# A change to a kernel

A Trainium2 kernel in Tile for eight cores. Each change is traced through the code before it is run; then its result is given, and at the end why.

## The reference

~~~python
import numpy as np
import jax
import jax.numpy as jnp
def _softmax(x, axis=-1):
    return jax.nn.softmax(x, axis=axis)
def _gelu(x):
    return jax.nn.gelu(x, approximate=True)
def _silu(x):
    return jax.nn.silu(x)
def _sigmoid(x):
    return jax.nn.sigmoid(x)
def _layernorm(x, axis=-1, eps=1e-05):
    m = jnp.mean(x, axis=axis, keepdims=True)
    v = jnp.var(x, axis=axis, keepdims=True)
    return (x - m) / jnp.sqrt(v + eps)
def _scatter_add(tgt, idx, src, axis=0):
    return tgt.at[idx].add(src)
def _segment_sum(src, seg, n):
    return jax.ops.segment_sum(src, seg, n)
kernel_name = 'mk_seq_postln_d1_jaxref_r8_26aad3'
def setup_float32(seed: int=0):
    np.random.seed(seed)
    _w = jnp.asarray
    def _L0_attn_setup():
        import jax, jax.numpy as jnp
        import numpy as np
        import math
        NUM_HEADS = 8
        D_HEAD = 128
        DEPTH = 1
        LAMBDA_INIT = 0.8 - 0.6 * math.exp(-0.3 * DEPTH)
        EPS = 1e-05
        key = jax.random.key(0)
        ks = jax.random.split(key, 10)
        B, N, D = (2, 256, 128)
        s = 0.02
        return {'X': jax.random.normal(ks[0], (B, N, D), jnp.float32), 'Wq': jax.random.normal(ks[1], (2 * D_HEAD * NUM_HEADS, D), jnp.float32) * s, 'Wk': jax.random.normal(ks[2], (2 * D_HEAD * NUM_HEADS, D), jnp.float32) * s, 'Wv': jax.random.normal(ks[3], (2 * D_HEAD * NUM_HEADS, D), jnp.float32) * s, 'Wo': jax.random.normal(ks[4], (D, 2 * D_HEAD * NUM_HEADS), jnp.float32) * s, 'lambda_q1': jax.random.normal(ks[5], (NUM_HEADS, D_HEAD), jnp.float32) * 0.1, 'lambda_k1': jax.random.normal(ks[6], (NUM_HEADS, D_HEAD), jnp.float32) * 0.1, 'lambda_q2': jax.random.normal(ks[7], (NUM_HEADS, D_HEAD), jnp.float32) * 0.1, 'lambda_k2': jax.random.normal(ks[8], (NUM_HEADS, D_HEAD), jnp.float32) * 0.1, 'rms_scale': jnp.ones((2 * D_HEAD,), jnp.float32)}
    _L0_attn_in = _L0_attn_setup()
    def _L0_ffn_setup():
        import jax, jax.numpy as jnp
        import numpy as np
        NUM_EXPERTS = 8
        EXPERT_CAPACITY = 2.0
        key = jax.random.key(0)
        k1, k2, k3, k4 = jax.random.split(key, 4)
        B, T, C, H, E = (4, 512, 128, 512, NUM_EXPERTS)
        x = jax.random.normal(k1, (B, T, C), jnp.float32)
        gate_w = jax.random.normal(k2, (C, E), jnp.float32) * 0.02
        w1 = jax.random.normal(k3, (E, C, H), jnp.float32) * 0.02
        w2 = jax.random.normal(k4, (E, H, C), jnp.float32) * 0.02
        return {'x': x, 'gate_w': gate_w, 'w1': w1, 'w2': w2}
    _L0_ffn_in = _L0_ffn_setup()
    _d = {'L0_attn_X': _L0_attn_in['X'], 'L0_attn_Wq': _L0_attn_in['Wq'], 'L0_attn_Wk': _L0_attn_in['Wk'], 'L0_attn_Wv': _L0_attn_in['Wv'], 'L0_attn_Wo': _L0_attn_in['Wo'], 'L0_attn_lambda_q1': _L0_attn_in['lambda_q1'], 'L0_attn_lambda_k1': _L0_attn_in['lambda_k1'], 'L0_attn_lambda_q2': _L0_attn_in['lambda_q2'], 'L0_attn_lambda_k2': _L0_attn_in['lambda_k2'], 'L0_attn_rms_scale': _L0_attn_in['rms_scale'], 'L0_ffn_gate_w': _L0_ffn_in['gate_w'], 'L0_ffn_w1': _L0_ffn_in['w1'], 'L0_ffn_w2': _L0_ffn_in['w2']}
    _x0 = _d['L0_attn_X']
    _d['L0_attn_X'] = jax.random.normal(jax.random.fold_in(jax.random.key(0), 1), (2, 1024, 128), dtype=_x0.dtype)
    del _x0
    return _d
def reference_float32(L0_attn_X, L0_attn_Wq, L0_attn_Wk, L0_attn_Wv, L0_attn_Wo, L0_attn_lambda_q1, L0_attn_lambda_k1, L0_attn_lambda_q2, L0_attn_lambda_k2, L0_attn_rms_scale, L0_ffn_gate_w, L0_ffn_w1, L0_ffn_w2):
    def _L0_attn_ref(X, Wq, Wk, Wv, Wo, lambda_q1, lambda_k1, lambda_q2, lambda_k2, rms_scale):
        import jax, jax.numpy as jnp
        import numpy as np
        import math
        NUM_HEADS = 8
        D_HEAD = 128
        DEPTH = 1
        LAMBDA_INIT = 0.8 - 0.6 * math.exp(-0.3 * DEPTH)
        EPS = 1e-05
        B, N, D = X.shape
        H, dh = (NUM_HEADS, D_HEAD)
        def proj(W):
            y = jnp.einsum('bnd,ed->bne', X, W)
            return y.reshape(B, N, H, 2 * dh).transpose(0, 2, 1, 3)
        Q = proj(Wq)
        K = proj(Wk)
        V = proj(Wv)
        Q1, Q2 = (Q[..., :dh], Q[..., dh:])
        K1, K2 = (K[..., :dh], K[..., dh:])
        lam1 = jnp.exp(jnp.sum(lambda_q1 * lambda_k1, axis=-1))
        lam2 = jnp.exp(jnp.sum(lambda_q2 * lambda_k2, axis=-1))
        lam = (lam1 - lam2 + LAMBDA_INIT)[None, :, None, None]
        scaling = 1.0 / math.sqrt(dh)
        A1 = jnp.einsum('bhqd,bhkd->bhqk', Q1, K1) * scaling
        A2 = jnp.einsum('bhqd,bhkd->bhqk', Q2, K2) * scaling
        attn = jax.nn.softmax(A1, axis=-1) - lam * jax.nn.softmax(A2, axis=-1)
        O = jnp.einsum('bhqk,bhkd->bhqd', attn, V)
        rms = jnp.sqrt(jnp.mean(O * O, axis=-1, keepdims=True) + EPS)
        O = O / rms * rms_scale
        O = O * (1.0 - LAMBDA_INIT)
        O = O.transpose(0, 2, 1, 3).reshape(B, N, H * 2 * dh)
        return jnp.einsum('bne,de->bnd', O, Wo)
    def _L0_ffn_ref(x, gate_w, w1, w2):
        import jax, jax.numpy as jnp
        import numpy as np
        NUM_EXPERTS = 8
        EXPERT_CAPACITY = 2.0
        B, T, C = x.shape
        E = gate_w.shape[1]
        cap = int(EXPERT_CAPACITY * T / E)
        scores = jnp.einsum('BTC,CE->BTE', x, gate_w)
        probs = jax.nn.softmax(scores, axis=-1)
        probs_et = jnp.transpose(probs, (0, 2, 1))
        top_p, top_idx = jax.lax.top_k(probs_et, cap)
        xin = jnp.take_along_axis(x[:, None, :, :], top_idx[..., None], axis=2)
        h = jax.nn.gelu(jnp.einsum('BElC,ECH->BElH', xin, w1), approximate=False)
        y = jnp.einsum('BElH,EHC->BElC', h, w2)
        y = y * top_p[..., None]
        b_idx = jnp.arange(B)[:, None, None]
        out = jnp.zeros((B, T, C), x.dtype).at[b_idx, top_idx].add(y)
        return out
    x = L0_attn_X
    x = _layernorm(x + _L0_attn_ref(x, L0_attn_Wq, L0_attn_Wk, L0_attn_Wv, L0_attn_Wo, L0_attn_lambda_q1, L0_attn_lambda_k1, L0_attn_lambda_q2, L0_attn_lambda_k2, L0_attn_rms_scale), axis=-1)
    x = _layernorm(x + _L0_ffn_ref(x, L0_ffn_gate_w, L0_ffn_w1, L0_ffn_w2), axis=-1)
    return x
_drawn_inputs = setup_float32
def setup_float32(seed=0):
    import zlib
    import numpy as np
    out = dict(_drawn_inputs(seed))
    spreads = {'L0_attn_rms_scale': (1.0, 0.2)}
    factors = {'L0_attn_lambda_k2': 3.025, 'L0_ffn_gate_w': 5.373, 'L0_ffn_w1': 4.805, 'L0_ffn_w2': 4.739}
    for name, (base, spread) in spreads.items():
        noise = np.random.default_rng([zlib.crc32(name.encode()), seed]).standard_normal(out[name].shape)
        drawn = base * np.exp(spread * noise) if base else spread * noise
        out[name] = jnp.asarray(drawn.astype(out[name].dtype))
    for name, factor in factors.items():
        out[name] = (out[name] * factor).astype(out[name].dtype)
    return out
def setup_inputs():
    return {k: jnp.asarray(v).astype(jnp.bfloat16) for k, v in setup_float32(0).items()}
def reference(**inputs):
    out = reference_float32(**{k: v.astype(jnp.float32) for k, v in inputs.items()})
    return jax.tree.map(lambda v: v.astype(jnp.bfloat16), out)
~~~

## The kernel

This version passes the check below. Parts that the changes do not touch are left out, as marked.

~~~python
import math
import concourse.bass as bass
from concourse import mybir
from concourse.libnrt import PhysicalAddress, get_dma_mask_from_physical, logical_to_physical_core_id
from concourse.masks import make_identity
F32 = mybir.dt.float32
F16 = mybir.dt.float16
BF = mybir.dt.bfloat16
ALU = mybir.AluOpType
ACTF = mybir.ActivationFunctionType
ENG = mybir.EngineType
LAMBDA_INIT = 0.8 - 0.6 * math.exp(-0.3)
SCALE = 1.0 / math.sqrt(128.0)
EPS = 1e-5
GROUP = [list(range(8))]
ROUNDS = 4
CAND = 32
S_MIN = 1.0
S_MAX = 32768.0
WAYS = CAND + 1
def input_shard_spec():
    return {"L0_attn_X": ("core_a", None, None)}
def kernel(tc, ins, outs):
    nc = tc.nc
    with tc.manual_schedule(engines={ENG.PE, ENG.Activation, ENG.DVE, ENG.Pool, ENG.SP}):
        kernel_body(tc, nc, ins, outs)
def kernel_body(tc, nc, ins, outs):
    X = ins["L0_attn_X"]
    out = outs[0]
    with tc.sbuf_pool(name="cst", bufs=1) as cst, tc.sbuf_pool(name="work", bufs=3) as work:
        wqo = cst.tile([128, 2, 128], BF, name="wqo")
        wko = cst.tile([128, 2, 128], BF, name="wko")
        wvo = cst.tile([128, 2, 128], BF, name="wvo")
        woo = cst.tile([128, 128, 2], BF, name="woo")
        wq0 = cst.tile([128, 2, 128], BF, name="wq0")
        wk0 = cst.tile([128, 2, 128], BF, name="wk0")
        xk = cst.tile([128, 8, 128], BF, name="xk")
        w1 = cst.tile([128, 8, 512], BF, name="w1")
        w2 = cst.tile([128, 8, 4, 128], BF, name="w2")
        gw = cst.tile([128, 8], BF, name="gw")
        gs = cst.tile([128, 2], BF, name="gs")
        lam4 = cst.tile([8, 4, 128], BF, name="lam4")
        Wq, Wk, Wv, Wo = (ins["L0_attn_W" + c] for c in "qkvo")
        pairs = "(p j) d -> p j d"
        warm = cst.tile([128, 256], BF, name="warm")
        idb = cst.tile([128, 128], BF, name="idb")
# ... lines 47 to 50 left out
        make_identity(nc, idb[:])
        nc.scalar.preload_act_table_set("natural_log_exp_and_others")
        pid_sp = nc.sync.partition_id()
        pid_act = nc.scalar.partition_id()
        hrow = bass.ds(pid_sp * 256, 256)
        hrow_act = bass.ds(pid_act * 256, 256)
        nc.sync.dma_start(out=wqo[:], in_=Wq[hrow, :].rearrange(pairs, j=2))
        nc.sync.dma_start(out=wko[:], in_=Wk[hrow, :].rearrange(pairs, j=2))
        nc.scalar.dma_start(out=woo[:], in_=Wo[:, hrow_act].rearrange("d (p j) -> d p j", j=2))
        nc.scalar.dma_start(out=wvo[:], in_=Wv[hrow_act, :].rearrange(pairs, j=2))
        nc.gpsimd.dma_start(out=gw[:], in_=ins["L0_ffn_gate_w"][:, :])
        nc.gpsimd.dma_start(out=gs[:], in_=ins["L0_attn_rms_scale"].rearrange("(p j) -> p j", j=2))
        for i, n in enumerate(("lambda_q1", "lambda_k1", "lambda_q2", "lambda_k2")):
            nc.sync.dma_start(out=lam4[:, i], in_=ins["L0_attn_" + n][:, :])
        idf = cst.tile([128, 128], F32, name="idf")
        idh = cst.tile([128, 136], F16, name="idh")
        onesf = cst.tile([128, 128], F32, name="onesf")
        onesb = cst.tile([128, 128], BF, name="onesb")
        onesh = cst.tile([128, 128], F16, name="onesh")
        mhalf = cst.tile([128, 2], F32, name="mhalf")
        epst = cst.tile([128, 1], F32, name="epst")
        xk1 = cst.tile([128, 8, 130], BF, name="xk1")
        nc.vector.memset(onesb[:], 1.0)
        nc.vector.memset(onesf[:], 1.0)
        nc.vector.memset(onesh[:], 1.0)
        nc.vector.memset(mhalf[:], -0.5)
        nc.vector.memset(epst[:], EPS)
        nc.vector.memset(xk1[:, :, 128:130], 1.0)
        ci = cst.tile([128, CAND], mybir.dt.int32, name="ci")
        cio = cst.tile([128, ROUNDS, CAND], F32, name="cio")
        nc.vector.tensor_copy(idf[:], idb[:])
        nc.vector.tensor_copy(idh[:, 0:128], idb[:])
        nc.gpsimd.tensor_copy(xk1[:, 0:4, 0:128], xk[:, 0:4])
        nc.gpsimd.tensor_copy(xk1[:, 4:8, 0:128], xk[:, 4:8])
        nc.gpsimd.iota(ci[:], [[1, CAND]], base=1, channel_multiplier=0)
        for r in range(ROUNDS):
            nc.gpsimd.tensor_scalar(cio[:, r], ci[:], float(WAYS) ** -(r + 1), None, op0=ALU.mult)
        allo = cst.tile([128, 8, 256], BF, name="allo")
        nc.gpsimd.memset(allo[:], 0.0)
        xoT = cst.tile([128, 256], BF, name="xoT")
        xT = cst.tile([128, 8, 128], BF, name="xT")
        M0 = cst.tile([128, 256], F16, name="M0")
        ownM = cst.tile([128, 256], F16, name="ownM")
        ownG = cst.tile([128, 264], F16, name="ownG")
        allM = cst.tile([128, 8, 256], F16, name="allM")
        allG = cst.tile([128, 8, 264], F16, name="allG")
        QT = cst.tile([128, 8, 512], F16, name="QT")
        nlam = cst.tile([128, 8], F32, name="nlam")
        acc = cst.tile([128, 2, 136], F32, name="acc")
        gsf = cst.tile([128, 2], F32, name="gsf")
        gwc = cst.tile([128, 8], F32, name="gwc")
        gwl = cst.tile([128, 8], F16, name="gwl")
        woT = cst.tile([128, 2, 136], F16, name="woT")
        rall = cst.tile([128, 8, 2, 2], F32, name="rall")
        okc = cst.tile([128, 1], F32, name="okc")
        flag = cst.tile([1, 1], mybir.dt.int32, name="flag")
        pid = nc.vector.partition_id()
        own_t = bass.ds((pid % 4) * 2, 2)
        x1 = cst.tile([128, 2, 128], F32, name="x1")
        x1b = cst.tile([128, 2, 128], BF, name="x1b")
        x1T = cst.tile([128, 256], BF, name="x1T")
        p = cst.tile([128, 2, 8], F32, name="p")
        pall = cst.tile([128, 8, 16], F32, name="pall")
        pown = cst.tile([128, 8, 2], F32, name="pown")
        tall = cst.tile([128, 8, 2], F32, name="tall")
        wm = cst.tile([128, 2, 8], F32, name="wm")
        z = cst.tile([128, 2, 128], F32, name="z")
        fin = cst.tile([128, 2, 128], BF, name="fin")
        def gate_and_x1(mv, rstd, t, heat):
            mxn = work.tile([128, 2], F32, name="mxn")
            d = work.tile([128, 2, 8], F32, name="d")
            se = work.tile([128, 2], F32, name="se")
            pe = work.tile([128, 2, 8], F32, name="pe")
            rse = work.tile([128, 2], F32, name="rse")
            nc.vector.tensor_reduce(mxn[:], acc[:, :, 128:136], axis=mybir.AxisListType.X, op=ALU.max)
            nc.vector.tensor_tensor(
                d[:], acc[:, :, 128:136], mxn[:].unsqueeze(2).to_broadcast([128, 2, 8]), op=ALU.subtract
            )
            nc.vector.tensor_tensor(d[:], d[:], rstd[:].unsqueeze(2).to_broadcast([128, 2, 8]), op=ALU.mult)
            nc.scalar.activation(pe[:], d[:], ACTF.Exp)
            for j in range(2):
                nc.vector.tensor_scalar(
                    x1b[:, j], acc[:, j, 0:128], mv[:, j, 0:1], rstd[:, j : j + 1], op0=ALU.subtract, op1=ALU.mult
                )
            nc.vector.tensor_reduce(se[:], pe[:], axis=mybir.AxisListType.X, op=ALU.add)
            nc.vector.reciprocal(rse[:], se[:])
            nc.vector.tensor_tensor(p[:], pe[:], rse[:].unsqueeze(2).to_broadcast([128, 2, 8]), op=ALU.mult)
            for j in range(2):
                nc.tensor.transpose(t[:, j * 128 : j * 128 + 128], x1b[:, j], idb[:])
            nc.vector.tensor_copy(x1T[:], t[:])
            for j in range(2):
                nc.gpsimd.tensor_scalar(
                    x1[:, j], acc[:, j, 0:128], mv[:, j, 0:1], rstd[:, j : j + 1], op0=ALU.subtract, op1=ALU.mult
                )
        def norm(rs, lam, us, js, P):
# ... lines 146 to 148 left out
            for j in js:
                t1[j] = work.tile([128, 128], F32, tag="t1%d" % j, name="t1")
                nc.vector.tensor_scalar(
                    t1[j][:], us[j][:, 1, 0:128], rs[:, j, 1:2], lam, op0=ALU.mult, op1=ALU.mult
                )
            for j in js:
                nc.vector.scalar_tensor_tensor(
                    out=P[:, j], in0=us[j][:, 0, 0:128], scalar=rs[:, j, 0:1], in1=t1[j][:],
                    op0=ALU.mult, op1=ALU.add,
                )
        def safe_attention():
            with tc.sbuf_pool(name="fb", bufs=1) as fb, tc.psum_pool(name="fp", bufs=1) as fp:
                xTf = fb.tile([128, 8, 128], F32, name="xTf")
                xoTf = fb.tile([128, 256], F32, name="xoTf")
# ... lines 163 to 165 left out
                t = fp.tile([128, 2, 8], F32, tag="a", name="fg")
# ... lines 167 to 171 left out
                with tc.For_i(0, 8, 1) as h:
                    rows = bass.ds(h * 256, 256)
                    wq = fb.tile([128, 2, 128], BF, tag="wq", name="wq")
                    wk = fb.tile([128, 2, 128], BF, tag="wk", name="wk")
                    nc.sync.dma_start(out=wq[:], in_=Wq[rows, :].rearrange("(m p) d -> p m d", m=2))
                    nc.sync.dma_start(out=wk[:], in_=Wk[rows, :].rearrange("(m p) d -> p m d", m=2))
                    us = fb.tile([128, 2, 2, 129], F32, tag="us", name="us")
                    for m in range(2):
                        Mf = fb.tile([128, 128], F32, tag="Mf", name="Mf")
                        Qf = fb.tile([128, 256], F32, tag="Qf", name="Qf")
                        t = fp.tile([128, 128], F32, tag="a", name="fm")
                        nc.tensor.matmul(t[:], lhsT=wq[:, m], rhs=wk[:, m], start=True, stop=True)
                        nc.vector.tensor_copy(Mf[:], t[:])
                        t = fp.tile([128, 256], F32, tag="b", name="fq")
                        nc.tensor.matmul(t[:], lhsT=Mf[:], rhs=xoTf[:], start=True, stop=True)
                        nc.vector.tensor_copy(Qf[:], t[:])
                        for j in range(2):
                            s = fp.tile([128, 2, 512], F32, tag="s", name="fs")
# ... lines 190 to 194 left out
                            mx = fb.tile([128, 1], F32, tag="mx", name="mx")
                            e = fb.tile([128, 8, 128], F16, tag="e", name="fe")
                            eT = fb.tile([128, 8, 128], F16, tag="eT", name="feT")
                            sv = s[:].rearrange("p k n -> p (k n)")
                            nc.vector.tensor_reduce(mx[:], sv, axis=mybir.AxisListType.X, op=ALU.max)
                            nc.vector.tensor_scalar(mx[:], mx[:], -SCALE, None, op0=ALU.mult)
                            nc.scalar.activation(
                                e[:].rearrange("p t q -> p (t q)"), sv, ACTF.Exp, scale=SCALE, bias=mx[:]
                            )
                            t = fp.tile([128, 8, 128], F16, tag="b", name="fet")
# ... lines 205 to 207 left out
                            u = fp.tile([128, 129], F32, tag="a", name="fu")
# ... lines 209 to 213 left out
                    P = fb.tile([128, 2, 128], F16, tag="P", name="fP")
                    PT = fb.tile([128, 2, 128], F16, tag="PT", name="fPT")
                    ss = fb.tile([128, 2], F32, tag="ss", name="fss")
                    junk = fb.tile([128, 128], F32, tag="junk", name="fjunk")
                    rs = fb.tile([128, 2, 2], F32, tag="rs", name="frs")
                    lam = fb.tile([128, 1], F32, tag="lam", name="flam")
                    nc.vector.tensor_copy(lam[:], nlam[:, bass.ds(h, 1)])
                    norm(rs, lam[:], [us[:, j] for j in range(2)], (0, 1), P)
                    t = fp.tile([128, 2, 128], F16, tag="a", name="ftp")
# ... lines 223 to 225 left out
                    for j in range(2):
                        gn = fp.tile([128, 264], F32, tag="b", name="fgn")
                        nc.tensor.matmul(
                            gn[:], lhsT=PT[:, j], rhs=allG[:, bass.ds(h, 1)].rearrange("p o f -> p (o f)"),
                            start=True, stop=True,
                        )
                        nc.vector.tensor_tensor_reduce(
                            out=junk[:], in0=gn[:, 0:128], in1=P[:, j], scale=1.0 / 256, scalar=EPS,
                            op0=ALU.mult, op1=ALU.add, accum_out=ss[:, j : j + 1],
                        )
                        nc.scalar.activation(ss[:, j : j + 1], ss[:, j : j + 1], ACTF.Ln)
                        nc.scalar.activation(ss[:, j : j + 1], ss[:, j : j + 1], ACTF.Exp, scale=-0.5)
                        nc.vector.scalar_tensor_tensor(
                            out=acc[:, j], in0=gn[:, 128:264], scalar=ss[:, j : j + 1], in1=acc[:, j],
                            op0=ALU.mult, op1=ALU.add,
                        )
                st = fb.tile([128, 2, 6], F32, name="fst")
                mv = fb.tile([128, 2, 2], F32, name="fmv")
                rstd = fb.tile([128, 2], F32, name="frstd")
# ... lines 245 to 249 left out
                gate_and_x1(mv, rstd, fp.tile([128, 256], BF, tag="a", name="fx1"), None)
        with tc.psum_pool(name="pS", bufs=3) as pS, tc.psum_pool(name="pU", bufs=3) as pU, tc.psum_pool(
            name="pM", bufs=1
        ) as pM:
            def misc(shape, dt, tag="mA", name="misc"):
                return pM.tile(shape, dt, tag=tag, name=name)
            def heat(n):
                t = pU.tile([128, 256], F32, tag="U", name="heat")
                for _ in range(n):
                    nc.tensor.matmul(t[:], lhsT=warm[:, 0:128], rhs=warm[:], start=True, stop=True)
            def maps(dst, wq, wk):
                ts = [misc([128, 128], F32, tag=tag, name="pmap") for tag in ("mA", "mB")]
                for j in range(2):
                    for m in range(2):
                        nc.tensor.matmul(
                            ts[m][:], lhsT=wq[m * 64 : m * 64 + 64, j], rhs=wk[m * 64 : m * 64 + 64, j],
                            start=(j == 0), stop=(j == 1),
                        )
                nc.scalar.copy(dst[:, 0:128], ts[0][:])
                nc.vector.tensor_copy(dst[:, 128:256], ts[1][:])
            def own_maps():
                maps(ownM, wqo, wko)
            def own_gate():
                nc.vector.tensor_copy(gsf[:], gs[:])
                t = misc([128, 8], F32, tag="mB", name="pgm")
                nc.tensor.matmul(t[:], lhsT=onesb[:], rhs=gw[:], start=True, stop=True)
                nc.vector.scalar_tensor_tensor(
                    out=gwc[:], in0=t[:], scalar=-1.0 / 128, in1=gw[:], op0=ALU.mult, op1=ALU.add
                )
                nc.vector.tensor_copy(idh[:, 128:136], gwc[:])
            def own_wo():
                t = misc([128, 2, 136], F32, tag="mA", name="pwo")
                for j in range(2):
                    nc.tensor.matmul(t[:, j], lhsT=woo[:, :, j], rhs=idh[:], start=True, stop=True)
                for j in range(2):
                    nc.vector.tensor_scalar(
                        woT[:, j], t[:, j], gsf[:, j : j + 1], 1.0 - LAMBDA_INIT, op0=ALU.mult, op1=ALU.mult
                    )
            def own_gn():
                t = misc([128, 264], F32, tag="mB", name="pgn")
                for j in range(2):
                    nc.tensor.matmul(t[:, 0:128], lhsT=wvo[:, j], rhs=wvo[:, j], start=(j == 0), stop=(j == 1))
                for j in range(2):
                    nc.tensor.matmul(t[:, 128:264], lhsT=wvo[:, j], rhs=woT[:, j], start=(j == 0), stop=(j == 1))
                nc.vector.tensor_copy(ownG[:], t[:])
            pid_pe = nc.tensor.partition_id()
            heat(5)
            maps(M0, wq0, wk0)
            heat(2)
            own_gate()
            tq = pS.tile([128, 2, 128], BF, tag="S", name="pxo")
            for j in range(2):
                nc.tensor.transpose(
                    tq[:, j], xk[:, bass.ds((pid_pe % 4) * 2 + j, 1), :].rearrange("p o d -> p (o d)"), idb[:]
                )
            nc.vector.tensor_copy(xoT[:], tq[:].rearrange("p j q -> p (j q)"))
            def emit_q(h, src):
                if h == 0:
                    for m, eng in ((0, nc.scalar.copy), (1, nc.vector.tensor_copy)):
                        t = misc([128, 256], F32, tag="mA" if m == 0 else "mB", name="pq0")
                        nc.tensor.matmul(
# ... lines 311 to 314 left out
                t = pS.tile([128, 512], F32, tag="S", name="pq")
# ... lines 316 to 321 left out
            tk = [pS.tile([128, 4, 128], BF, tag="S", name="pxk") for _ in range(2)]
# ... lines 323 to 331 left out
            ls = cst.tile([8, 2], F32, name="ls")
            le = cst.tile([8, 2], F32, name="le")
            def lam_a():
                pr = work.tile([8, 128], F32, name="pr")
                for i in range(2):
                    nc.vector.tensor_tensor_reduce(
                        out=pr[:], in0=lam4[:, 2 * i], in1=lam4[:, 2 * i + 1], scale=1.0, scalar=0.0,
                        op0=ALU.mult, op1=ALU.add, accum_out=ls[:, i : i + 1],
                    )
                nc.scalar.activation(le[:], ls[:], ACTF.Exp)
                nc.vector.tensor_tensor(gwl[:], gwc[:], idh[:, 128:136], op=ALU.subtract)
            def lam_b():
                nl8 = cst.tile([8, 1], F32, name="nl8")
# ... lines 345 to 347 left out
                dl = cst.tile([8, 8], F32, name="dl")
                nc.vector.tensor_scalar(dl[:], idf[0:8, 0:8], nl8[:], None, op0=ALU.mult)
                t = misc([128, 3, 8], F32, name="plam")
                nc.tensor.matmul(t[:, 0], lhsT=onesf[0:8, :], rhs=dl[:], start=True, stop=True)
# ... lines 352 to 359 left out
            U = {}
            E = {}
            PP = {}
            def qk(i):
                h, kt = divmod(i, 8)
                s = pS.tile([128, 512], F32, tag="S", name="S")
                if h < 7:
                    nc.tensor.matmul(s[:], lhsT=xT[:, kt], rhs=QT[:, h], start=True, stop=True)
                else:
                    j, u = divmod(kt, 4)
                    qv = QT[:, h].rearrange("p (m j q) -> p m j q", m=2, j=2)[:, :, j]
# ... lines 371 to 375 left out
                e = work.tile([128, 4, 128], F16, tag="E", bufs=8, name="E")
                nc.scalar.activation(e[:].rearrange("p a q -> p (a q)"), s[:], ACTF.Exp, scale=SCALE)
                E[i] = e
            def pv(i):
                h, kt = divmod(i, 8)
                if kt == 0:
                    U[h] = [pU.tile([128, 2, 129], F32, tag="U", name="U") for _ in range(2)]
                e = E.pop(i)
                if h < 7:
                    todo = [(j, m, kt, m * 2 + j) for j in range(2) for m in range(2)]
                else:
                    j, u = divmod(kt, 4)
                    todo = [(j, m, 2 * u + k, k * 2 + m) for k in range(2) for m in range(2)]
# ... lines 389 to 393 left out
            def us_copy(h):
                us = work.tile([128, 2, 2, 129], F32, tag="us", name="us")
                for j in range(2):
                    nc.vector.tensor_copy(us[:, j], U[h][j][:])
                PP[h] = [us]
            def post_norm(h):
                P = work.tile([128, 2, 128], F16, tag="P", name="P")
                norm(rall[:, h], nlam[:, h : h + 1], [PP[h][0][:, j] if h < 6 else U[h][j][:] for j in range(2)], (0, 1), P)
                PP[h] = [P]
            def post_t(h):
                P = PP[h][0]
                tp = misc([128, 2, 128], F16, tag="mA", name="tp")
                for j in range(2):
                    nc.tensor.transpose(tp[:, j], P[:, j], idh[:, 0:128])
                PT = work.tile([128, 2, 128], F16, tag="PT", name="PT")
                nc.scalar.copy(PT[:], tp[:])
                PP[h].append(PT)
            def post_gn(h):
                P, PT = PP[h]
                ss = work.tile([128, 2], F32, tag="ss", name="ss")
                gns = []
                for j in range(2):
                    gn = misc([128, 264], F32, tag="mA" if j == 0 else "mB", name="gn")
                    nc.tensor.matmul(gn[:], lhsT=PT[:, j], rhs=allG[:, h], start=True, stop=True)
                    gns.append(gn)
                for j in range(2):
                    junk = work.tile([128, 128], F32, tag="junk", name="junk")
                    nc.vector.tensor_tensor_reduce(
                        out=junk[:], in0=gns[j][:, 0:128], in1=P[:, j], scale=1.0 / 256, scalar=EPS,
                        op0=ALU.mult, op1=ALU.add, accum_out=ss[:, j : j + 1],
                    )
                r = work.tile([128, 2], F32, tag="r", name="r")
                nc.gpsimd.tensor_tensor(r[:], ss[:], mhalf[:], op=ALU.pow)
                PP[h] = [gns, r]
            def post_acc(h):
                gns, r = PP[h]
                for j in range(2):
                    nc.vector.scalar_tensor_tensor(
                        out=acc[:, j], in0=gns[j][:, 128:264], scalar=r[:, j : j + 1], in1=acc[:, j],
                        op0=ALU.mult, op1=ALU.add,
                    )
            P7 = work.tile([128, 2, 128], F16, tag="P", name="P")
            PT7 = work.tile([128, 2, 128], F16, tag="PT", name="PT")
            ss7 = work.tile([128, 2], F32, tag="ss", name="ss")
            r7 = work.tile([128, 2], F32, tag="r", name="r")
            st = work.tile([128, 2, 6], F32, tag="st", name="st")
            mv = work.tile([128, 2, 2], F32, tag="mv", name="mv")
            rstd = work.tile([128, 2], F32, name="rstd1")
            gn7 = {}
            def last_norm(j):
                norm(rall[:, 7], nlam[:, 7:8], [U[7][k][:] for k in range(2)], (j,), P7)
            def last_t(j):
                tp = pS.tile([128, 128], F16, tag="S", name="tp7")
                nc.tensor.transpose(tp[:], P7[:, j], idh[:, 0:128])
                nc.scalar.copy(PT7[:, j], tp[:])
            def last_gn(j):
                gn = gn7[j] = pS.tile([128, 264], F32, tag="S", name="gn7")
                nc.tensor.matmul(gn[:], lhsT=PT7[:, j], rhs=allG[:, 7], start=True, stop=True)
            def last_ss(j):
                junk = work.tile([128, 128], F32, tag="junk", name="junk")
                nc.vector.tensor_tensor_reduce(
                    out=junk[:], in0=gn7[j][:, 0:128], in1=P7[:, j], scale=1.0 / 256, scalar=EPS,
                    op0=ALU.mult, op1=ALU.add, accum_out=ss7[:, j : j + 1],
                )
            def last_r(j):
                nc.scalar.activation(r7[:, j : j + 1], ss7[:, j : j + 1], ACTF.Ln)
                nc.scalar.activation(r7[:, j : j + 1], r7[:, j : j + 1], ACTF.Exp, scale=-0.5)
            def last_acc(j):
                nc.vector.scalar_tensor_tensor(
                    out=acc[:, j], in0=gn7[j][:, 128:264], scalar=r7[:, j : j + 1], in1=acc[:, j],
                    op0=ALU.mult, op1=ALU.add,
                )
                nc.vector.bn_stats(st[:, j], acc[:, j, 0:128])
                nc.vector.bn_aggr(mv[:, j], st[:, j])
                nc.scalar.activation(rstd[:, j : j + 1], mv[:, j, 1:2], ACTF.Ln, bias=epst[:])
                nc.scalar.activation(rstd[:, j : j + 1], rstd[:, j : j + 1], ACTF.Exp, scale=-0.5)
            NT = 64
            LAG = 3
# ... lines 472 to 526 left out
            last_gn(0)
            heat(5)
            last_norm(1)
            last_t(1)
            last_ss(0)
            last_r(0)
            heat(2)
            last_gn(1)
            post_acc(6)
            okr = work.tile([128, 32], F32, name="okr")
            rv = rall[:].rearrange("p h j m -> p (h j m)")
            nc.vector.tensor_scalar(okr[:], rv, 1.0 / S_MAX, None, op0=ALU.is_ge)
            nc.vector.scalar_tensor_tensor(
                out=okr[:], in0=rv, scalar=1.0 / S_MIN, in1=okr[:], op0=ALU.is_le, op1=ALU.mult, accum_out=okc[:]
            )
            okp = misc([1, 1], F32, tag="mA", name="okp")
            nc.tensor.matmul(okp[:], lhsT=okc[:], rhs=onesf[:, 0:1], start=True, stop=True)
            last_ss(1)
            last_r(1)
            last_acc(0)
            nc.vector.tensor_scalar(flag[:], okp[:], 128 * 32 - 0.5, None, op0=ALU.is_lt)
            last_acc(1)
            heat(14)
            gate_and_x1(mv, rstd, pS.tile([128, 256], BF, tag="S", name="x1Tp"), heat)
            unsafe = nc.values_load(flag[0:1, 0:1], min_val=0, max_val=1)
        with tc.If(unsafe > 0, preferred_fallthrough_block=False):
            safe_attention()
        with tc.collective(replica_groups=GROUP, shared_outs=[pall[:]], sems=1) as cc:
            (recv,) = cc.sems
            cc.remote_dma_broadcast_einops(
                pall[:], p[:].rearrange("p j e -> p (j e)"), remote_sem=recv, repeat="R p f -> S p R f"
            )
            cc.wait_inc(recv, 16, acquire=[pall[:]])
        with tc.psum_pool(name="pg", bufs=1, reuse_waits="tile") as pg, tc.psum_pool(
            name="ph", bufs=3, reuse_waits="tile"
        ) as ph, tc.psum_pool(name="py", bufs=1, reuse_waits="tile") as py:
            def heat2(n):
                t = py.tile([128, 256], F32, tag="Y2", name="heat2")
                for _ in range(n):
                    nc.tensor.matmul(t[:], lhsT=warm[:, 0:128], rhs=warm[:], start=True, stop=True)
            heat2(5)
            Ys = cst.tile([128, 8, 2, 128], BF, name="Ys")
            hts = {}
            Y = {}
            def ytile(e, j):
                if e < 6:
                    if e % 2 == 0 and j == 0:
                        Y[e // 2] = py.tile([128, 2, 2, 128], F32, tag="Y%d" % (e // 2), name="Y")
                    return Y[e // 2][:, e % 2, j]
                if e == 6:
                    Y[3 + j] = py.tile([128, 2, 128], F32, tag="Y%d" % j, name="Y")
                return Y[3 + j][:, e % 2]
            def f1(e, k2):
                if k2 == 0:
                    hts[e] = work.tile([128, 4, 256], BF, tag="hT", name="hT")
                t = ph.tile([128, 2, 256], F32, tag="h", name="h")
                for k in range(2):
                    nc.tensor.matmul(
                        t[:, k], lhsT=w1[:, e, bass.ds(2 * k2 + k, 128, 4)], rhs=x1T[:], start=True, stop=True
                    )
                nc.scalar.activation(hts[e][:, 2 * k2 : 2 * k2 + 2], t[:], ACTF.Gelu)
            def f2(e, j):
                y = ytile(e, j)
                for k in range(4):
                    nc.tensor.matmul(
                        y, lhsT=hts[e][:, k, j * 128 : j * 128 + 128], rhs=w2[:, e, k],
                        start=(k == 0), stop=(k == 3),
                    )
            def ys(g):
                nc.scalar.copy(Ys[:, 2 * g : 2 * g + 2], Y[g][:])
            resid = {}
            base = {}
            kks = {}
            cmps = {}
            def search_init():
                for b in range(2):
                    resid[b] = work.tile([128, 8], F32, tag="resid%d" % b, name="resid")
                    nc.vector.tensor_copy(
                        resid[b][:].rearrange("p (r j) -> p r j", j=2),
                        pall[:].rearrange("p r (j e) -> p r j e", j=2)[:, 4 * b : 4 * b + 4, :, bass.ds(pid, 1)]
                        .rearrange("p r j o -> p r (j o)"),
                    )
            def search_cmp(r, b):
                cmp = cmps[b] = work.tile([128, 8, CAND], F16, tag="cmp%d" % b, name="cmp")
                nc.vector.tensor_tensor(
                    cmp[:], resid[b][:].unsqueeze(2).to_broadcast([128, 8, CAND]),
                    cio[:, r].unsqueeze(1).to_broadcast([128, 8, CAND]), op=ALU.is_ge,
                )
            def search_cnt(r, b):
                step = float(WAYS) ** -(r + 1)
                cmp = cmps[b]
                cnt = pg.tile([128, CAND], F32, tag="g%d" % b, name="cnt")
                for k in range(8):
                    nc.tensor.matmul(cnt[:], lhsT=onesh[:], rhs=cmp[:, k], start=(k == 0), stop=(k == 7))
                kk = work.tile([128, 1], F32, tag="kk%d" % b, name="kk")
                cj = work.tile([128, CAND], F32, tag="cj", name="cj")
                nc.vector.tensor_scalar(cj[:], cnt[:], 255.5, 0.0, op0=ALU.is_ge, op1=ALU.add, accum_out=kk[:])
                if r + 1 < ROUNDS:
                    ksn = work.tile([128, 1], F32, tag="ks%d" % b, name="ks")
                    new = work.tile([128, 8], F32, tag="resid%d" % b, name="resid")
                    nc.vector.scalar_tensor_tensor(
                        out=new[:], in0=kk[:].to_broadcast([128, 8]), scalar=-step, in1=resid[b][:],
                        op0=ALU.mult, op1=ALU.add,
                    )
                    resid[b] = new
                    nc.gpsimd.tensor_scalar(ksn[:], kk[:], step, base.get(b, 0.0), op0=ALU.mult, op1=ALU.add)
                    base[b] = ksn[:, 0:1]
                else:
                    nc.vector.tensor_scalar(thr2[:, b : b + 1], kk[:], step, base[b], op0=ALU.mult, op1=ALU.add)
            thr2 = cst.tile([128, 2], F32, name="thr2")
            def thresholds():
                with tc.collective(replica_groups=GROUP, shared_outs=[tall[:]], sems=1) as cc:
                    (recv,) = cc.sems
                    cc.remote_dma_broadcast_einops(tall[:], thr2[:], remote_sem=recv, repeat="R p f -> S p R f")
                    cc.wait_inc(recv, 16, acquire=[tall[:]])
                tv = tall[:, :, bass.ds(pid // 4, 1)].rearrange("p e o -> p o e").to_broadcast([128, 2, 8])
                nc.vector.tensor_tensor(wm[:], p[:], tv, op=ALU.is_ge)
                nc.vector.tensor_tensor(wm[:], wm[:], p[:], op=ALU.mult)
            search_init()
            search_cmp(0, 0)
# ... lines 647 to 651 left out
            for n in range(3, 20):
                if n < 16:
                    f1(n // 2, n % 2)
                if 3 <= n < 3 + 2 * ROUNDS:
                    r, b = divmod(n - 3, 2)
                    search_cnt(r, b)
                    if r + 1 < ROUNDS:
                        search_cmp(r + 1, b)
                m = n - 4
                if m >= 0:
                    f2(m // 2, m % 2)
                    if m in (3, 7, 11):
                        ys(m // 4)
                if n == 3 + 2 * ROUNDS:
                    thresholds()
            D = cst.tile([128, 2, 8, 128], F16, name="D")
            def diag(j, e, eng):
                if eng is nc.scalar:
                    nc.scalar.activation(D[:, j, e], idh[:, 0:128], ACTF.Copy, scale=wm[:, j, e : e + 1])
                else:
                    eng.tensor_scalar(D[:, j, e], idh[:, 0:128], wm[:, j, e : e + 1], None, op0=ALU.mult)
            nc.scalar.preload_act_table_set("natural_log_exp_and_others")
            for j in range(2):
                for e in range(8):
                    diag(j, e, nc.gpsimd if e == 7 else nc.vector)
            for j in range(2):
                nc.vector.tensor_copy(Ys[:, 6:8, j], Y[3 + j][:])
            zp = [pg.tile([128, 128], F32, tag="g%d" % j, name="zp") for j in range(2)]
            st = work.tile([128, 2, 6], F32, tag="st", name="st2")
            mv = work.tile([128, 2, 2], F32, tag="mv", name="mv2")
            rstd = work.tile([128, 2], F32, name="rstd2")
            for es in ((0, 6), (6, 8)):
                for j in range(2):
                    for e in range(*es):
                        nc.tensor.matmul(zp[j][:], lhsT=D[:, j, e], rhs=Ys[:, e, j], start=(e == 0), stop=(e == 7))
            for j in range(2):
                nc.vector.tensor_tensor(z[:, j], zp[j][:], x1[:, j], op=ALU.add)
            for j in range(2):
                nc.vector.bn_stats(st[:, j], z[:, j])
# ... lines 691 to 694 left out
            for j in range(2):
                nc.vector.tensor_scalar(
                    fin[:, j], z[:, j], mv[:, j, 0:1], rstd[:, j : j + 1], op0=ALU.subtract, op1=ALU.mult
                )
        parts = [slice(0, 48), slice(48, 96), slice(96, 128)]
        with tc.collective(replica_groups=GROUP, shared_outs=[allo[:]], sems=3) as cc:
            for arm in tc.SwitchCoreId([ENG.Pool]):
# ... lines 702 to 709 left out
                for part, sem in zip(parts, cc.sems):
                    cc.remote_dma(
                        allo[part, rank], fin[part].rearrange("p j d -> p (j d)"), remote_sem=sem, pid=chip[0].pnc,
                        routing_id=chip[0].rid, dma_engine_mask=masks[rank],
                    )
# ... lines 715 to 723 left out
~~~

## The check

Each version is built for the chip and then run in the instruction-level simulator with its race detector on. The run must end, and the outputs must be finite and agree with the reference within bounds. A version can fail by a data race, a semaphore race, a deadlock, NaN or inf, wrong values, a read of memory that it has not written, or a refusal by the build. The simulator fills memory that was never written with NaN and refuses most reads of bytes that still belong to an earlier tile. Tile gives a tile its slot at its first write; tiles of one tag take their slots in the order in which the code first writes them, while other ready work may be reordered; a deadlock over slots is found when the kernel is built.

## Change 1, to the kernel above

~~~diff
--- before.py
+++ after.py
@@ -17,7 +17,7 @@
 CAND = 32
 S_MIN = 1.0
 S_MAX = 32768.0
-WAYS = CAND + 1
+SLACK = 1.0 / 64
 def input_shard_spec():
     return {"L0_attn_X": ("core_a", None, None)}
 def kernel(tc, ins, outs):
@@ -76,15 +76,14 @@
         nc.vector.memset(mhalf[:], -0.5)
         nc.vector.memset(epst[:], EPS)
         nc.vector.memset(xk1[:, :, 128:130], 1.0)
-        ci = cst.tile([128, CAND], mybir.dt.int32, name="ci")
-        cio = cst.tile([128, ROUNDS, CAND], F32, name="cio")
+        ci = cst.tile([128, CAND, 8], mybir.dt.int32, name="ci")
+        cand = cst.tile([128, CAND, 8], F16, name="cand")
         nc.vector.tensor_copy(idf[:], idb[:])
         nc.vector.tensor_copy(idh[:, 0:128], idb[:])
         nc.gpsimd.tensor_copy(xk1[:, 0:4, 0:128], xk[:, 0:4])
         nc.gpsimd.tensor_copy(xk1[:, 4:8, 0:128], xk[:, 4:8])
-        nc.gpsimd.iota(ci[:], [[1, CAND]], base=1, channel_multiplier=0)
-        for r in range(ROUNDS):
-            nc.gpsimd.tensor_scalar(cio[:, r], ci[:], float(WAYS) ** -(r + 1), None, op0=ALU.mult)
+        nc.gpsimd.iota(ci[:], [[1, CAND], [0, 8]], base=1, channel_multiplier=0)
+        nc.gpsimd.tensor_copy(cand[:], ci[:])
         allo = cst.tile([128, 8, 256], BF, name="allo")
         nc.gpsimd.memset(allo[:], 0.0)
         xoT = cst.tile([128, 256], BF, name="xoT")
@@ -105,6 +104,7 @@
         okc = cst.tile([128, 1], F32, name="okc")
         flag = cst.tile([1, 1], mybir.dt.int32, name="flag")
         pid = nc.vector.partition_id()
+        pid_pool = nc.gpsimd.partition_id()
         own_t = bass.ds((pid % 4) * 2, 2)
         x1 = cst.tile([128, 2, 128], F32, name="x1")
         x1b = cst.tile([128, 2, 128], BF, name="x1b")
@@ -546,8 +546,9 @@
             last_acc(0)
             nc.vector.tensor_scalar(flag[:], okp[:], 128 * 32 - 0.5, None, op0=ALU.is_lt)
             last_acc(1)
-            heat(14)
+            heat(24)
             gate_and_x1(mv, rstd, pS.tile([128, 256], BF, tag="S", name="x1Tp"), heat)
+            heat(4)
             unsafe = nc.values_load(flag[0:1, 0:1], min_val=0, max_val=1)
         with tc.If(unsafe > 0, preferred_fallthrough_block=False):
             safe_attention()
@@ -594,43 +595,57 @@
                     )
             def ys(g):
                 nc.scalar.copy(Ys[:, 2 * g : 2 * g + 2], Y[g][:])
-            resid = {}
+            u32 = {}
+            u16 = {}
             base = {}
-            kks = {}
             cmps = {}
             def search_init():
                 for b in range(2):
-                    resid[b] = work.tile([128, 8], F32, tag="resid%d" % b, name="resid")
-                    nc.vector.tensor_copy(
-                        resid[b][:].rearrange("p (r j) -> p r j", j=2),
-                        pall[:].rearrange("p r (j e) -> p r j e", j=2)[:, 4 * b : 4 * b + 4, :, bass.ds(pid, 1)]
-                        .rearrange("p r j o -> p r (j o)"),
+                    pb = pall[:].rearrange("p r (j e) -> p r j e", j=2)[:, 4 * b : 4 * b + 4, :, bass.ds(pid, 1)]
+                    u16[b] = work.tile([128, 8], F16, tag="ua%d" % b, name="u16")
+                    nc.vector.tensor_scalar(
+                        u16[b][:].rearrange("p (r j) -> p r j", j=2), pb.rearrange("p r j o -> p r (j o)"),
+                        float(CAND), None, op0=ALU.mult,
+                    )
+                for b in range(2):
+                    pb = pall[:].rearrange("p r (j e) -> p r j e", j=2)[:, 4 * b : 4 * b + 4, :, bass.ds(pid_pool, 1)]
+                    u32[b] = work.tile([128, 8], F32, tag="ub%d" % b, name="u32")
+                    nc.gpsimd.tensor_scalar(
+                        u32[b][:].rearrange("p (r j) -> p r j", j=2), pb.rearrange("p r j o -> p r (j o)"),
+                        float(CAND), None, op0=ALU.mult,
                     )
             def search_cmp(r, b):
-                cmp = cmps[b] = work.tile([128, 8, CAND], F16, tag="cmp%d" % b, name="cmp")
+                cmp = cmps[b] = work.tile([128, CAND, 8], F16, tag="cmp%d" % b, name="cmp")
                 nc.vector.tensor_tensor(
-                    cmp[:], resid[b][:].unsqueeze(2).to_broadcast([128, 8, CAND]),
-                    cio[:, r].unsqueeze(1).to_broadcast([128, 8, CAND]), op=ALU.is_ge,
+                    cmp[:], u16[b][:].unsqueeze(1).to_broadcast([128, CAND, 8]), cand[:], op=ALU.is_ge
                 )
             def search_cnt(r, b):
-                step = float(WAYS) ** -(r + 1)
+                step = float(CAND) ** -(r + 1)
                 cmp = cmps[b]
                 cnt = pg.tile([128, CAND], F32, tag="g%d" % b, name="cnt")
                 for k in range(8):
-                    nc.tensor.matmul(cnt[:], lhsT=onesh[:], rhs=cmp[:, k], start=(k == 0), stop=(k == 7))
+                    nc.tensor.matmul(cnt[:], lhsT=onesh[:], rhs=cmp[:, :, k], start=(k == 0), stop=(k == 7))
                 kk = work.tile([128, 1], F32, tag="kk%d" % b, name="kk")
                 cj = work.tile([128, CAND], F32, tag="cj", name="cj")
-                nc.vector.tensor_scalar(cj[:], cnt[:], 255.5, 0.0, op0=ALU.is_ge, op1=ALU.add, accum_out=kk[:])
+                nc.vector.tensor_scalar(
+                    cj[:], cnt[:], 255.5, -SLACK / CAND, op0=ALU.is_ge, op1=ALU.add, accum_out=kk[:]
+                )
                 if r + 1 < ROUNDS:
-                    ksn = work.tile([128, 1], F32, tag="ks%d" % b, name="ks")
-                    new = work.tile([128, 8], F32, tag="resid%d" % b, name="resid")
-                    nc.vector.scalar_tensor_tensor(
-                        out=new[:], in0=kk[:].to_broadcast([128, 8]), scalar=-step, in1=resid[b][:],
-                        op0=ALU.mult, op1=ALU.add,
-                    )
-                    resid[b] = new
-                    nc.gpsimd.tensor_scalar(ksn[:], kk[:], step, base.get(b, 0.0), op0=ALU.mult, op1=ALU.add)
-                    base[b] = ksn[:, 0:1]
+                    ua = work.tile([128, 8], F16, tag="ua%d" % b, name="u16")
+                    nc.vector.tensor_scalar(
+                        ua[:], u32[b][:], kk[:], float(CAND), op0=ALU.subtract, op1=ALU.mult
+                    )
+                    ub = work.tile([128, 8], F32, tag="ub%d" % b, name="u32")
+                    nc.gpsimd.tensor_scalar(
+                        ub[:], u32[b][:], kk[:], float(CAND), op0=ALU.subtract, op1=ALU.mult
+                    )
+                    if r == 1:
+                        nc.gpsimd.tensor_scalar(ub[:], ub[:], 1024.0, -1024.0, op0=ALU.min, op1=ALU.max)
+                    u16[b] = ua
+                    u32[b] = ub
+                    ks = work.tile([128, 1], F32, tag="ks%d" % b, name="ks")
+                    nc.gpsimd.tensor_scalar(ks[:], kk[:], step, base.get(b, 0.0), op0=ALU.mult, op1=ALU.add)
+                    base[b] = ks[:, 0:1]
                 else:
                     nc.vector.tensor_scalar(thr2[:, b : b + 1], kk[:], step, base[b], op0=ALU.mult, op1=ALU.add)
             thr2 = cst.tile([128, 2], F32, name="thr2")
@@ -670,12 +685,12 @@
                     nc.scalar.activation(D[:, j, e], idh[:, 0:128], ACTF.Copy, scale=wm[:, j, e : e + 1])
                 else:
                     eng.tensor_scalar(D[:, j, e], idh[:, 0:128], wm[:, j, e : e + 1], None, op0=ALU.mult)
+            for j in range(2):
+                for e in range(8):
+                    diag(j, e, nc.gpsimd if e >= 6 else nc.vector)
+            nc.scalar.copy(Ys[:, 6:8, 0], Y[3][:])
             nc.scalar.preload_act_table_set("natural_log_exp_and_others")
-            for j in range(2):
-                for e in range(8):
-                    diag(j, e, nc.gpsimd if e == 7 else nc.vector)
-            for j in range(2):
-                nc.vector.tensor_copy(Ys[:, 6:8, j], Y[3 + j][:])
+            nc.vector.tensor_copy(Ys[:, 6:8, 1], Y[4][:])
             zp = [pg.tile([128, 128], F32, tag="g%d" % j, name="zp") for j in range(2)]
             st = work.tile([128, 2, 6], F32, tag="st", name="st2")
             mv = work.tile([128, 2, 2], F32, tag="mv", name="mv2")
~~~

### Trace

1. Hunks in order.
 - `WAYS` is replaced by `SLACK = 1.0 / 64`.
 - `ci` becomes [128,32,8] int32; `cio` is replaced by fp16 `cand` [128,32,8], filled by Pool.
 - `pid_pool` is added on Pool.
 - `heat(14)` becomes `heat(24)`, and a `heat(4)` follows `gate_and_x1` (PSUM tag "U").
 - The search keeps two residuals, `u16` (tags ua0/ua1) and `u32` (tags ub0/ub1); `cmp` becomes [128,32,8]; base 33 becomes 32; a slack goes into `kk`; a clamp at r==1.
 - The tail moves the e=6 diagonals to Pool and the Y[3] evacuation to ScalarE, ahead of the table preload.

2. Constants. `iota(ci[:], [[1, CAND], [0, 8]], base=1, ...)` gives 1..32, each repeated 8 times. `nc.gpsimd.tensor_copy(cand[:], ci[:])` converts to fp16, where 1..32 are exact. Both run on Pool over the same 16 partitions per core, all in SBUF. The only printed readers of `cio` and `WAYS` were in the search, and both are rewritten. In `cst` the growth is 1024-128 bytes for `ci` plus 512-512 for `cand`, under 1 KiB per partition. Lines 647 to 651 are left out and are not guessed at.

3. Heat. Do the ten extra matmuls and the new `heat(4)` lack a slot? Tag "U" has three. U[7] holds two, last read by `last_norm(1)`, which comes earlier in the code. Heat tiles have no reader, so each frees when its matmuls end. `heat(4)` stands after the transposes of x1b on PE and waits on nothing later. The PSUM pools that follow carry `reuse_waits="tile"`, which makes each of their tiles wait only for the old users of its own bank. No cycle appears.

4. `search_init`. DVE writes `u16[b]` from `pall[..., bass.ds(pid, 1)]`; Pool writes `u32[b]` with `pid_pool`. Is Pool's read of `pall` ordered after the remote writes? `cc.wait_inc(recv, 16, acquire=[pall[:]])` names the buffer, not an engine, and stands before either reader, so the new reader falls under the same acquire. Each engine uses its own register. The view is [128,4,2,1] folded to [128,4,2], matching the output's "(r j)" split. `pall` is SBUF, so Pool may read it.

5. Shapes in `search_cmp`: `u16[b][:].unsqueeze(1)` broadcast to [128,32,8] against `cand[:]` of that shape, output fp16. `search_cnt` takes `rhs=cmp[:, :, k]`, 32 columns with a step of 8 elements, k=0..7; `cnt` is 32 fp32 columns in one bank, with start at k=0 and stop at k=7. Sums reach 1024 in fp32 PSUM, exact. The capacity is 2*1024/8 = 256, so 255.5 is the right cut.

6. Does rounding to fp16 lose the threshold token? Let u be 32 times its probability. Between 16 and 32 the fp16 spacing is 1/64, so u16 >= c allows u32 >= c - 1/128. Read as a sum of 32 terms, each the comparison plus -SLACK/32, `kk` gives c - 1/64. On that reading the residual lies between 1/128 and 1+1/64; times 32 it is 0.25 to 32.5. The candidates 1..32 cover that: at 32.5 the count is 32 and 0.5 remains. If the addend were instead a single initial value, the slack would be 1/2048, and only a token rounded upward near an integer could be missed, by at most about 2.4e-4 of probability; that would touch few tokens. The printed use in `okr`, where op1 is mult yet `okc` is a sum over elements, is a `scalar_tensor_tensor` and does not settle the reading.

7. Overflow to infinity in fp16?
 - Round 0: u is at most 32. With kk between -1/64 and 32, the next values lie within about ±1024.5.
 - r=1: `ua` is computed from the unclamped old `u32`, up to (1024.5+1/64)*32 = 32785, and down to about -33.8 thousand. fp16 holds 65504.
 - After r==1 the new `ub` is clamped to ±1024.
 - r=2: again within about ±33.8 thousand.

 The clamp changes no comparison: values above 32.5 stay above every candidate ((1024-32)*32 = 31744), and large negatives stay negative.

8. Final threshold. Steps are 2^-5, 2^-10, 2^-15, 2^-20, powers of two, so products with kk are exact. On step 6's reading, where kk is a multiple of 1/64, bases of the first three rounds are multiples of 2^-21. On that reading the last sum rounds once; an exact value not above the representable p rounds to a value not above p, so `is_ge` keeps token 256. The resolution of 2^-20 is about that of 33^-4.

9. Slots and order in the search. `ua` and `ub` are each written at init, r=0, 1, 2: four writes over three slots. The fourth reuses the init tile, whose readers were `search_cmp(0,b)` and the r=0 updates, long past. `ub` at r==1 is clamped in place by Pool, elementwise on each core's own partitions. DVE's `ua` reads the old `u32[b]`, not the new `ub`, and Tile tracks that cross-engine read. `ks` feeds `base[b]` in the next round; at r=3 DVE reads `base[b]`, written by Pool at r=2. `kk` pointer scalars are [128,1] fp32 with immediates; the in-place Pool min/max has only immediates. All start at partition 0, so the Trainium skill's Vector-engine hang rule about inputs starting in different quadrants is not met.

10. Tail. Pool writes `D[:, j, 6]` and `D[:, j, 7]` from `idh` and `wm`, all SBUF. `nc.scalar.copy(Ys[:, 6:8, 0], Y[3][:])`: both are [128,2,128]; Y[3] is tag Y0 and Y[4] tag Y1, separate banks, so ScalarE and DVE do not meet in one. The Trainium skill's ScalarE page says copy is filler in every table set, so copying before the preload is sound. The zp matmuls for es (6,8) depend on both copies and on Pool's D; nothing those wait for depends on zp. Is the zp slot free? Tags g0/g1 were last read by `cj` at r=3, which precedes `thresholds()`.

11. Weighing. No fault follows from the printed lines. The riskiest new access is fp16 `u16`, where range and rounding could spoil the selection; `nc.gpsimd.tensor_scalar(ub[:], ub[:], 1024.0, -1024.0, ...)` closes the range and, on step 6's reading, `-SLACK / CAND` the rounding. Pool's new read of `pall` is closed by the acquire. The forecast is a pass, with residual doubt over the accumulator's treatment of the second scalar.

Verdict before the run: it passes the check (chance of passing: 86 in 100).

### Result

The version passed the check.

## Why change 1 passed

A near version produced NaN or inf:

~~~text
concourse.bass_interp.WorkerFailure: Worker process crashed during simulation: 1 (exit code 1), 2 (exit code 1), 3 (exit code 1), 4 (exit code 1), 5 (exit code 1), 6 (exit code 1), 7 (exit code 1), 8 (exit code 1)
Worker 1 raised bass_rust.NonfiniteError: u16_1602 has 28032 nonfinite elements, 85.546875%
(The other workers' errors are in this exception's `raised`, and on stderr.)
~~~

From that version to this one:

~~~diff
--- before.py
+++ after.py
@@ -640,4 +640,6 @@
                         ub[:], u32[b][:], kk[:], float(CAND), op0=ALU.subtract, op1=ALU.mult
                     )
+                    if r == 1:
+                        nc.gpsimd.tensor_scalar(ub[:], ub[:], 1024.0, -1024.0, op0=ALU.min, op1=ALU.max)
                     u16[b] = ua
                     u32[b] = ub
~~~

The riskiest place is the fp16 residual. Each round but the last writes `ua` into an F16 tile as `(u32 - kk) * 32`, so a token far from the threshold grows about 32 times per round. From probabilities, `u32` starts at most 32, reaches about 1024.5 after r=0 and about 32785 after r=1. fp16 still holds those, since its largest value is 65504. At r=2 an unclamped 32785 would become about 1.05 million, which is inf in fp16.

`nc.gpsimd.tensor_scalar(ub[:], ub[:], 1024.0, -1024.0, op0=ALU.min, op1=ALU.max)` under `if r == 1` bounds the `u32` that r=2 reads, so its `ua` stays within about ±33.8 thousand. No comparison changes: a clamped high token still gives at least (1024 - 32) * 32 = 31744, and a low one stays negative.

The near version lacks exactly this clamp with its `if`, and its message names `u16` as nonfinite. Only the r=2 write can be that large. The 28032 elements at 85.546875% make a total of 32768 = 128 * 32 * 8, likely the broadcast read in `search_cmp`; that is 876 of the tile's 1024 values. The rule is fp16 range, applied to the code's arithmetic.

On a chip. No chip run of this version is shown, and a pass in the simulator leaves that open.

The trace in hindsight. The forecast was right. Step 7 decided it: it follows the growth round by round and places the clamp before r=2, though it never computes the unclamped million.

Step 2, "The only printed readers of `cio` and `WAYS` were in the search": false, the fill loop of `cio` also read `float(WAYS)`. Step 3, "The PSUM pools that follow carry `reuse_waits="tile"`": false for `fp` in `safe_attention`, which has none. Step 6, "0.5 remains": on its reading of `kk`, 32.5 - (32 - 1/64) is 0.515625, still within range. Step 7, "values above 32.5 stay above every candidate": its arithmetic shows this only for values at the clamp; on the same reading, with `kk` at 32 - 1/64, a value of 32.6 becomes about 19.7. The clamp leaves such a value alone, so it still changes no comparison.

Step 6's reading of `accum_out` is a guess; the pass does not tell per-element slack from one initial value.

To carry over. When a search rescales its residual each round and keeps a copy in fp16, multiply out the largest magnitude of both signs for every round against 65504, including elements already decided. Check that any clamp acts on the value the overflowing round reads.
